# A change to a kernel

A Trainium2 kernel in raw Bass. Each change is traced through the code before it is run; then its result is given, and at the end why.

## The inputs

From the reference program:

~~~python
kernel_name = 'mk_hybrid_d1_jaxref_r4_9d0803'
~~~

The reference program's inputs, by name, type and shape:

~~~text
L0_attn_a_x: float32 [2, 2048, 256]
L0_attn_a_Wq: float32 [256, 256]
L0_attn_a_bq: float32 [256]
L0_attn_a_Wk: float32 [256, 64]
L0_attn_a_bk: float32 [64]
L0_attn_a_Wv: float32 [256, 64]
L0_attn_a_bv: float32 [64]
L0_attn_a_Wo: float32 [256, 256]
L0_attn_a_bo: float32 [256]
L0_attn_b_Wq: float32 [256, 256]
L0_attn_b_Wk: float32 [256, 256]
L0_attn_b_Wv: float32 [256, 256]
L0_attn_b_Wo: float32 [256, 256]
L0_attn_b_Wg1: float32 [256, 16]
L0_attn_b_Wg2: float32 [16, 256]
L0_attn_b_ln_w: float32 [256]
L0_attn_b_ln_b: float32 [256]
L0_ffn_cn_w1: float32 [256, 256]
L0_ffn_cn_b1: float32 [256]
L0_ffn_cn_w2: float32 [256, 128]
L0_ffn_cn_b2: float32 [128]
L0_ffn_cn_w3: float32 [128, 64]
L0_ffn_cn_b3: float32 [64]
L0_ffn_cn_w4: float32 [64, 1]
L0_ffn_cn_b4: float32 [1]
L0_ffn_gc_w1: float32 [256, 128]
L0_ffn_gc_b1: float32 [128]
L0_ffn_gc_w2: float32 [128, 64]
L0_ffn_gc_b2: float32 [64]
L0_ffn_gc_w3: float32 [64, 1]
L0_ffn_gc_b3: float32 [1]
L0_ffn_adaptive_range: float32 [1]
~~~

## The kernel

This version passes the check below. Parts that the changes do not touch are left out, as marked.

~~~python
from contextlib import ExitStack
import numpy as np
import concourse.bass as bass
from concourse import mybir
F32 = mybir.dt.float32
BF16 = mybir.dt.bfloat16
ACT = mybir.ActivationFunctionType
ALU = mybir.AluOpType
AX_X = mybir.AxisListType.X
P = 128
BATCH, SEQ, DIM = 2, 2048, 256
TOKENS = BATCH * SEQ
KT = DIM // P
CH = 512
NCH = TOKENS // CH
HEADS, KV_HEADS, HD = 16, 4, 16
GROUP = HEADS // KV_HEADS
KVD = KV_HEADS * HD
EPS = 1e-5
CPG = SEQ // CH
NKV = BATCH * KV_HEADS
STEPS = NKV * CPG
KTILES = SEQ // P
UNITS = KTILES * GROUP
MAXU = GROUP * (CH // P) * 2
Q_STACK = ((0, 3), (0, 2), (0, 1))
K_STACK = ((0, 3), (1, 2), (2, 1))
ROWS = 6 * HD
ROWS_M = ROWS + 2
STORED = 3 * (KT + 1)
LOADED = 16 * (len(Q_STACK) + len(K_STACK))
BEHIND = 3
GANG = 4
CYCLES = 3
FN = CYCLES * NCH
AHEAD = 16
MAXMM = 2 * MAXU
TURN = 2
GLOBAL_AT = NCH - 4
Y_LAG = 5
LAG = 3
TILES = TOKENS // P
TPB = SEQ // P
HPK = P // HD
def hybrid_block(nc, x, wq, bq, wk, bk, wv, bv, wo, bo, lq, lk, lv, lo, g1, g2, ln_w, ln_b,
                 c1, d1, c2, d2, c3, d3, c4, d4, e1, f1, e2, f2, e3, f3, ar,
                 ident_in, cos_in, sin_in, causal_in, head_in, diag_in, sign_in, out):
    with ExitStack() as ctx:
        def sb(name, shape, dt=F32):
            return ctx.enter_context(nc.sbuf_tensor(name, shape, dt))
        def sem(name):
            return ctx.enter_context(nc.semaphore(name))
        q_scr = nc.dram_tensor("q_scr", [STEPS, GROUP, 3, HD, CH], BF16, kind="Internal").ap()
        k_scr = nc.dram_tensor("k_scr", [NKV, 3, HD, SEQ], BF16, kind="Internal").ap()
        o_scr = nc.dram_tensor("o_scr", [STEPS, GROUP, 32, CH], F32, kind="Internal").ap()
        inv_scr = nc.dram_tensor("inv_scr", [STEPS * GROUP, CH], F32, kind="Internal").ap()
        ps = ctx.enter_context(nc.psum_tensor("ps", [P, 8, CH], F32))
        XT = sb("XT", [P, KT, TOKENS])
        YT = sb("YT", [P, KT, TOKENS])
        ident = sb("ident", [P, P])
        ones = sb("ones", [P, P])
        eps = sb("eps", [P, 1])
        pick = sb("pick", [P, GANG, P])
        wq_s = sb("wq_s", [P, KT, DIM])
        wkk_s = sb("wkk_s", [P, KT, 2 * KVD])
        wv_s = sb("wv_s", [P, KT, KVD])
        wo_s = sb("wo_s", [P, KT, DIM])
        bv_s = sb("bv_s", [P, KVD])
        c1_s = sb("c1_s", [P, KT, DIM])
        c2_s = sb("c2_s", [P, KT, P])
        c3_s = sb("c3_s", [P, 64])
        c4_s = sb("c4_s", [64, P])
        e1_s = sb("e1_s", [P, KT, P])
        e2_s = sb("e2_s", [P, 64])
        e3_s = sb("e3_s", [64, P])
        last_c = sb("last_c", [64, 2])
        lqk_s = sb("lqk_s", [P, KT, 2 * DIM])
        lv_s = sb("lv_s", [P, KT, DIM])
        lo_s = sb("lo_s", [P, KT, DIM])
        g1_s = sb("g1_s", [P, KT, HD])
        g2_s = sb("g2_s", [HD, DIM])
        cos_s = sb("cos_s", [P, TPB, HD // 2])
        sin_s = sb("sin_s", [P, TPB, HD // 2])
        causal = sb("causal", [P, P])
        head = sb("head", [P, HPK])
        diag = sb("diag", [P, HEADS, HD])
        bias = sb("bias", [P, 20])
        BQ, BK, BO, D1, D2, D3, D4, F1, F2, F3, AR, LW, LB, SG = 0, 2, 3, 5, 7, 8, 9, 10, 11, 12, 13, 14, 16, 18
        half_b = sb("half_b", [P, 2])
        coup = sb("coup", [P, 4])
        def col(v):
            return v.rearrange("(p a) -> p a", a=1)
        def tiled(w):
            return w.rearrange("(k p) n -> p k n", p=P)
        weights = [
            (wq_s[:], tiled(wq)),
            (wkk_s[:, :, 0:KVD], tiled(wk)), (wkk_s[:, :, KVD:2 * KVD], tiled(wk)), (wv_s[:], tiled(wv)),
            (bias[0:KVD, BK:BK + 1], col(bk)), (bias[KVD:P, BK:BK + 1], col(bk)),
# ... lines 99 to 133 left out
        WORK = 13 * 1024
        work = sb("work", [P, WORK])
        at = [0]
        def take(*shape, dt=F32):
            n = int(np.prod(shape))
            words = n if dt == F32 else n // 2
            ap = work[:, at[0]:at[0] + words]
            at[0] += words
            assert at[0] <= WORK, at[0]
            if dt != F32:
                ap = ap.bitcast(dt)
            names = "abcd"[:len(shape)]
            return ap.rearrange(f"p ({' '.join(names)}) -> p {' '.join(names)}", **dict(zip(names, shape)))
        qkf = take(2, 3, CH)
        part = take(2, 3, 3, CH, dt=BF16)
        projections_end = at[0]
        at[0] = 0
        kb, qb = take(2, SEQ, dt=BF16), take(2, GROUP, CH, dt=BF16)
        vst = take(2, KTILES, 32)
        prob = take(8, CH)
        assert at[0] >= projections_end
        ka, qa = take(2, SEQ, dt=BF16), take(2, GROUP, CH, dt=BF16)
        at[0] = 0
        a_in, a_inv, den = take(2, KT, CH), take(2, KT, CH), take(CH)
        at[0] = 0
        h1, h2, h3 = take(2, KT, CH), take(2, CH), take(2, CH)
        th, cs, tw = take(NCH, CH), take(2, CH), take(2, KT, CH)
        at[0] = 0
# ... lines 162 to 174 left out
        at[0] = WORK - GANG * KT * CH
# ... lines 176 to 181 left out
        names = """id_ld w_ld consts cols c_dve x_tr x_eva x_evd ln_mean ln_cent ln_sq ln_var ln_std ln_rec ln_out g_var g_std g_rec g_bc
            p_mm p_act p_res p_mid p_low p_val v_ones kb_ones a_mm a_max a_fin a_tr
            nm_hi nm_lo m_ld qk_mm exp_ok pv_mm o_ev v_st den_ld den_inv inv_st o_norm o_mm
            o_res f_csum f_sum f_g f_ga f_cb f_h1 f_a1 f_h2 f_a2 f_h3 f_a3 f_z f_th f_cs f_tw f_up f_out
# ... lines 186 to 188 left out
        S = {n: sem(n) for n in names}
        (id_ld, w_ld, consts, cols, c_dve, x_tr, x_eva, x_evd, ln_mean, ln_cent, ln_sq, ln_var, ln_std, ln_rec, ln_out, g_var, g_std, g_rec, g_bc,
         p_mm, p_act, p_res, p_mid, p_low, p_val, v_ones, kb_ones, a_mm, a_max, a_fin, a_tr,
         nm_hi, nm_lo, m_ld, qk_mm, exp_ok, pv_mm, o_ev, v_st, den_ld, den_inv, inv_st, o_norm, o_mm,
         o_res, f_csum, f_sum, f_g, f_ga, f_cb, f_h1, f_a1, f_h2, f_a2, f_h3, f_a3, f_z, f_th, f_cs, f_tw, f_up, f_out,
         l_hm, l_hg, l_ys, l_qk, l_vg, l_silu, l_v, l_gate, l_rt, l_rope, l_t, l_kt, l_qt, l_qx, l_e, l_em,
         l_o, l_s, l_sx, l_oe, l_ot, l_r, l_bn, l_mv, l_ve, l_rs, l_n, l_y, l_ye, l_w, l_x,
         y_tr, y_eva, y_evd, ) = [S[n] for n in names]
        x_ld, p_st, qa_ld, qb_ld, o_st, o_ld, y_st = (
            [sem(f"{n}{p}") for p in range(2)] for n in ("x_ld", "p_st", "qa_ld", "qb_ld", "o_st", "o_ld", "y_st"))
        def ch(c):
            return slice(c * CH, (c + 1) * CH)
        def kv_of(s):
            return s // (CPG * KV_HEADS) * KV_HEADS + s % KV_HEADS
        def is_tile(m):
            return not isinstance(m, int) or 0 <= m < TILES
# ... lines 205 to 209 left out
                visit(2 * i + 5, 1, 2 * i + 7)
            for n in range(TPB - 2, TPB + 2):
                visit(n, n % 2, n + 2 - TPB)
            with eng.Fori(0, (TPB - 4) // 2) as i:
                visit(2 * i + TPB + 2, 0, 2 * i + 4)
                visit(2 * i + TPB + 3, 1, 2 * i + 5)
            for n in range(TILES - 2, TILES + 2):
                visit(n, n % 2, 0)
        def wait(eng, s, value):
            if not isinstance(value, int) or value > 0:
                eng.wait_ge(s, value)
        block = ctx.enter_context(nc.Block())
        @block.sync
        def _(sp):
            xr = x.rearrange("b (c t p) f -> (b c) p t f", t=4, p=P)
            yr = out.rearrange("b (c t p) f -> (b c) p t f", t=4, p=P)
            sp.dma_start(ident[:], ident_in).then_inc(id_ld, 16)
            share = -(-len(weights) // (NCH - 1))
            for c in range(NCH):
                wait(sp, x_tr, c - 1)
                sp.dma_start(x_row[:, c % 2], xr[c]).then_inc(x_ld[c % 2], 16)
                if c >= 1:
                    for dst, src in weights[(c - 1) * share:c * share]:
                        sp.dma_start(dst, src).then_inc(w_ld, 16)
            def load(q_dst, k_dst, p, s, done):
                done = done[p]
                row = 0
                for first, n in Q_STACK:
                    sp.dma_start(q_dst[row:row + n * HD, p],
                                 q_scr[s, :, 0:n].rearrange("j r d n -> (r d) j n")).then_inc(done, 16)
                    row += n * HD
                row = 0
                for first, n in K_STACK:
                    sp.dma_start(k_dst[row:row + n * HD, p],
                                 k_scr[kv_of(s), first:first + 1].broadcast_to((n, HD, SEQ))).then_inc(done, 16)
                    row += n * HD
            for c in range(NCH):
                b, c4 = c // CPG, c % CPG
                for pt, done in ((0, p_act), (1, p_mid), (2, p_low)):
                    sp.wait_ge(done, c + 1)
                    for kt in range(KT):
                        s = c * KV_HEADS + 2 * kt
                        sp.dma_start(q_scr[s:s + 2, :, pt].rearrange("g j d n -> (g j) d n"),
                                     part[:, c % 2, pt, kt, :]).then_inc(p_st[c % 2], 16)
                    sp.dma_start(k_scr[b * KV_HEADS:(b + 1) * KV_HEADS, pt, :, ch(c4)],
                                 part[0:64, c % 2, pt, 2, :]).then_inc(p_st[c % 2], 16)
                if c == CPG - 1:
                    for p in range(2):
                        sp.wait_ge(p_st[p], 16 * STORED * (c + 1) // 2)
                    for s in (0, 1):
                        load(qa, ka, s, s, qa_ld)
            for p in range(2):
                sp.wait_ge(p_st[p], 16 * STORED * NCH // 2)
            def leave(s, p, more):
                if more:
                    sp.wait_ge(nm_lo, s + 2)
                    for r in range(2):
                        sp.dma_start(qb[ROWS + r:ROWS + r + 1, 1 - p].rearrange("p j n -> p (j n)"),
                                     negm[:, r, :]).then_inc(m_ld, 16)
                sp.wait_ge(o_ev, s + 1)
                sp.dma_start(o_scr[s].rearrange("j r n -> (j r) n"), o_sb[:, p, :]).then_inc(o_st[p], 16)
            def refill(s, p):
                load(qb, kb, p, s + 2, qb_ld)
            def refill_max(s, p):
                sp.wait_ge(a_tr, s + 1)
                load(qa, ka, p, s + 2, qa_ld)
            sp.wait_ge(kb_ones, 2)
            for s in (0, 1):
                load(qb, kb, s, s, qb_ld)
            sp.wait_ge(nm_lo, 1)
            for r in range(2):
                sp.dma_start(qb[ROWS + r:ROWS + r + 1, 0].rearrange("p j n -> p (j n)"), negm[:, r, :]).then_inc(m_ld, 16)
            refill_max(0, 0)
            with sp.Fori(0, STEPS // 2 - 2) as i:
                for p in range(2):
                    leave(2 * i + p, p, True)
                    refill(2 * i + p, p)
                    refill_max(2 * i + p + 1, 1 - p)
            leave(STEPS - 4, 0, True)
            refill(STEPS - 4, 0)
            refill_max(STEPS - 3, 1)
            leave(STEPS - 3, 1, True)
            refill(STEPS - 3, 1)
            leave(STEPS - 2, 0, True)
            leave(STEPS - 1, 1, False)
            for p in range(2):
                sp.wait_ge(o_st[p], 16 * STEPS // 2)
            sp.dma_start(den, o_scr[:, :, HD, :].rearrange("s j n -> (s j) n")).then_inc(den_ld, 16)
            def load_sums(c):
                for kt in range(KT):
                    s = c * KV_HEADS + 2 * kt
                    sp.dma_start(a_in[:, c % 2, kt, :],
                                 o_scr[s:s + 2, :, 0:HD, :].rearrange("g j d n -> (g j) d n")).then_inc(o_ld[c % 2], 16)
            def load_inverses(c):
                for kt in range(KT):
                    r = (c * KV_HEADS + 2 * kt) * GROUP
                    sp.dma_start(a_inv[:, c % 2, kt, :],
                                 inv_scr[r:r + 2 * GROUP, :].rearrange("j (a n) -> j a n", a=1)
                                 .broadcast_to((2 * GROUP, HD, CH))).then_inc(o_ld[c % 2], 16)
            load_sums(0)
            load_sums(1)
            sp.wait_ge(den_inv, 1)
            sp.dma_start(inv_scr, den).then_inc(inv_st, 16)
            sp.wait_ge(inv_st, 16)
            load_inverses(0)
            load_inverses(1)
            for c in range(2, NCH):
                sp.wait_ge(o_mm, c - 1)
                load_sums(c)
                load_inverses(c)
            for c in range(NCH):
                sp.wait_ge(y_eva, c + 1)
                sp.wait_ge(y_evd, c + 1)
                sp.dma_start(yr[c], x_row[:, c % 2]).then_inc(y_st[c % 2], 16)
            for p in range(2):
                sp.wait_ge(y_st[p], 16 * NCH // 2)
        @block.tensor
        def _(pe):
            mm = pe.matmul
            def mean(k, c):
                wait(pe, ln_cent, k * NCH + c - 1)
                for kt in range(KT):
                    m = mm(ps[:, 5 + c % 2, :], ones[:], XT[:, kt, ch(c)], start=kt == 0, stop=kt == KT - 1)
                m.then_inc(ln_mean, 1)
            def variance(k, v):
                pe.wait_ge(ln_sq, k * NCH + v + 1)
                wait(pe, ln_std, k * NCH + v)
                for kt in range(KT):
                    m = mm(ps[:, 7, :], ones[:], sq[:, v % 2, kt, :], start=kt == 0, stop=kt == KT - 1)
                m.then_inc(ln_var, 1)
            def gang_variance(k, g):
                pe.wait_ge(ln_sq, k * NCH + GANG * (g + 1))
                wait(pe, g_std, 2 * (k - 1) + g)
                for kt in range(KT):
                    for j in range(GANG):
                        m = mm(ps[32 * j:32 * j + 32, 7, :], ones[:, 0:32], sq_gang[:, j, kt, :],
                               start=kt == 0, stop=kt == KT - 1)
                m.then_inc(g_var, 1)
            def spread_root(k, c):
                g, j = c // GANG, c % GANG
                pe.wait_ge(g_rec, 2 * (k - 1) + g + 1)
                if c >= 2:
                    pe.wait_ge(ln_out, k * NCH + c - 1)
                mm(ps[:, 3 + c % 2, :], pick[:, j, :], rec[:, g, :], start=True, stop=True).then_inc(g_bc, 1)
            def layer_norm(k, ready, then=None, early=None):
                def means(*chunks):
                    for c in chunks:
                        ready(c)
                        mean(k, c)
                def roots(*chunks):
                    for c in chunks:
                        spread_root(k, c)
                        if then and c >= 2:
                            then(c - 2)
# ... lines 364 to 385 left out
            def project_chunk(c):
                pe.wait_ge(ln_out, c + 1)
                wait(pe, p_act, c)
                wait(pe, p_val, c)
                for n in range(3):
# ... lines 391 to 397 left out
                               start=kt == 0, stop=kt == KT - 1)
                m.then_inc(p_mm, 1)
            pe.wait_ge(x_eva, NCH)
            pe.wait_ge(x_evd, NCH)
            pe.wait_ge(w_ld, 16 * len(weights))
            for c in range(NCH + BEHIND):
                if c < NCH:
                    mean(0, c)
                if 1 <= c <= NCH:
                    variance(0, c - 1)
                if c >= BEHIND:
                    project_chunk(c - BEHIND)
            pe.wait_ge(p_act, NCH)
            pe.wait_ge(p_val, NCH)
            def max_mm(i, p, n):
                s, u, half = 2 * i + p, n // 2, n % 2
                j, qt, hk = u // 8, u // 2 % 4, u % 2
                if n == 0:
                    pe.wait_ge(qa_ld[p], LOADED * (i + 1))
                if n == 2:
                    wait(pe, nm_lo, s)
                if half == 0:
                    wait(pe, a_max, MAXU * s + u - 1)
                m = mm(ps[:, 2 * (u % 2) + half, :], qa[0:ROWS, p, j, qt * P:(qt + 1) * P],
                       ka[0:ROWS, p, (2 * hk + half) * CH:(2 * hk + half + 1) * CH], start=True, stop=True)
                if half == 1:
                    m.then_inc(a_mm, 1)
            def max_transpose(s):
                pe.wait_ge(a_fin, s + 1)
                pe.transpose(ps[0:MAXU // 2, 2, 0:P], mxq[:], ident[:]).then_inc(a_tr, 1)
            def step(i, p, ahead):
                s = 2 * i + p
                def sums(t):
                    pe.wait_ge(exp_ok, UNITS * s + GROUP * (t + 1))
                    if t == 0:
                        pe.wait_ge(v_st, s + 1)
                        wait(pe, o_ev, s)
                    for j in range(GROUP):
                        m = mm(ps[32 * j:32 * j + 32, 7, :], vst[:, p, t, :], prob[:, (GROUP * t + j) % 8, :],
                               start=t == 0, stop=t == KTILES - 1)
                    m.then_inc(pv_mm, 1)
                def maxima(k):
                    n = k + AHEAD
                    if n < MAXMM and ahead >= 1:
                        max_mm(i + p, 1 - p, n)
                    if n >= MAXMM and ahead >= 2:
                        max_mm(i + 1, p, n - MAXMM)
                pe.wait_ge(qb_ld[p], LOADED * (i + 1))
                pe.wait_ge(m_ld, 32 * (s + 1))
                for t in range(KTILES):
                    for j in range(GROUP):
                        u = GROUP * t + j
                        wait(pe, exp_ok, UNITS * s + u - 2)
                        mm(ps[:, 4 + u % 3, :], kb[0:ROWS_M, p, t * P:(t + 1) * P], qb[0:ROWS_M, p, j, :],
                           start=True, stop=True).then_inc(qk_mm, 1)
                        if u == MAXMM - AHEAD + TURN and ahead >= 1:
                            max_transpose(s + 1)
                        maxima(u)
                    if t >= 1:
                        sums(t - 1)
                sums(KTILES - 1)
            for n in range(MAXMM):
                max_mm(0, 0, n)
            max_transpose(0)
            for n in range(AHEAD):
                max_mm(0, 1, n)
            pe.wait_ge(kb_ones, 2)
            step(0, 0, 2)
            step(0, 1, 2)
            with pe.Fori(1, STEPS // 2 - 1) as i:
                step(i, 0, 2)
                step(i, 1, 2)
            step(STEPS // 2 - 1, 0, 1)
            step(STEPS // 2 - 1, 1, 0)
            pe.wait_ge(nm_lo, STEPS)
            for c in range(NCH):
                pe.wait_ge(o_norm, c + 1)
                wait(pe, o_res, c - 1)
                for mt in range(KT):
                    for kt in range(KT):
                        m = mm(ps[:, 2 * (c % 2) + mt, :], wo_s[:, kt, mt * P:(mt + 1) * P], a_in[:, c % 2, kt, :],
                               start=kt == 0, stop=kt == KT - 1)
                m.then_inc(o_mm, 1)
            pe.wait_ge(exp_ok, UNITS * STEPS)
            pe.wait_ge(cols, 3)
            pe.wait_ge(o_ev, STEPS)
            def feed_forward(k, ready):
                base = k * FN
                def global_net(layer):
                    if layer == 0:
                        pe.wait_ge(f_sum, k + 1)
                        for kt in range(KT):
                            m = mm(ps[:, 5, 0:BATCH], e1_s[:, kt, :], gm[:, kt, :], start=kt == 0, stop=kt == KT - 1)
                    else:
                        pe.wait_ge(f_ga, 3 * k + layer)
                    if layer == 1:
                        m = mm(ps[0:64, 6, 0:BATCH], e2_s[:], gh1[:], start=True, stop=True)
                    if layer == 2:
                        m = mm(ps[:, 5, 0:BATCH], e3_s[:], gh2[0:64, :], start=True, stop=True)
                    m.then_inc(f_g, 1)
                def layers(n, c, has):
                    if has(0):
                        if has(-NCH):
                            pe.wait_ge(f_up, base + n - NCH + 1)
                        else:
                            pe.wait_ge(ln_out, (2 * k + 1) * NCH + n + 1)
                        if has(-1):
                            pe.wait_ge(f_a1, base + n)
                        for mt in range(KT):
                            for kt in range(KT):
                                m = mm(ps[:, mt, :], c1_s[:, kt, mt * P:(mt + 1) * P], YT[:, kt, ch(c)],
                                       start=kt == 0, stop=kt == KT - 1)
                        m.then_inc(f_h1, 1)
                    if has(-1):
                        pe.wait_ge(f_a1, base + n)
                        if has(-2):
                            pe.wait_ge(f_a2, base + n - 1)
                        for kt in range(KT):
                            m = mm(ps[:, 2, :], c2_s[:, kt, :], h1[:, (c - 1) % 2, kt, :], start=kt == 0, stop=kt == KT - 1)
                        m.then_inc(f_h2, 1)
                    if has(-2):
                        pe.wait_ge(f_a2, base + n - 1)
                        if has(-3):
                            pe.wait_ge(f_a3, base + n - 2)
                        else:
                            pe.wait_ge(ln_out, (2 * k + 2) * NCH)
                        mm(ps[0:64, 3, :], c3_s[:], h2[:, (c - 2) % 2, :], start=True, stop=True).then_inc(f_h3, 1)
                    if has(-3):
                        pe.wait_ge(f_a3, base + n - 2)
                        if has(-4):
                            pe.wait_ge(f_th, base + n - 3)
                        mm(ps[:, 4, :], c4_s[0:64, :], h3[0:64, (c - 3) % 2, :], start=True, stop=True).then_inc(f_z, 1)
                def first(n):
                    layers(n, n, lambda d: n + d >= 0)
# ... lines 532 to 561 left out
            def gate_inner(c):
                pe.wait_ge(ln_out, 2 * NCH + c + 1)
                wait(pe, l_hg, c - 1)
                for kt in range(KT):
                    m = mm(ps[0:HD, c % 2, :], g1_s[:, kt, :], YT[:, kt, ch(c)], start=kt == 0, stop=kt == KT - 1)
                m.then_inc(l_hm, 1)
# ... lines 568 to 571 left out
            def project_qk(n, p):
                pe.wait_ge(l_ys, n + 1)
                wait(pe, l_silu, n)
                for kt in range(KT):
                    m = mm(ps[:, 0, :], y_st8[:, p, kt, :], lqk_s[:, kt, :], start=kt == 0, stop=kt == KT - 1)
                m.then_inc(l_qk, 1)
            def project_vg(n, p):
                wait(pe, l_v, n)
                wait(pe, l_gate, n)
                for kt in range(KT):
                    mm(ps[:, 1, 0:DIM], y_st8[:, p, kt, :], lv_s[:, kt, :], start=kt == 0, stop=kt == KT - 1)
                mm(ps[:, 1, DIM:2 * DIM], hg_tile[:, p, :], g2_s[:], start=True, stop=True).then_inc(l_vg, 1)
            def turn(n, p):
                pe.wait_ge(l_rope, n + 1)
                wait(pe, l_kt, n)
                wait(pe, l_qt, n)
                wait(pe, l_qx, n)
                wait(pe, l_ye, n - 2)
                for i in range(2 * KT):
                    m = pe.transpose(ps[:, 2, i * P:(i + 1) * P], qk_r[:, p, i * P:(i + 1) * P], ident[:])
                m.then_inc(l_t, 1)
            def energy(n, p, quarter):
                kt, half = quarter // 2, quarter % 2
                if quarter == 0:
                    pe.wait_ge(l_kt, n + 1)
                    pe.wait_ge(l_qx, n + 1)
                wait(pe, l_em, 4 * n + quarter - 1)
                mm(ps[:, 3 + half, :], k_t[:, p, kt, :], q_x[:, kt, 4 * half:4 * half + 4, :],
                   start=True, stop=True).then_inc(l_e, 1)
# ... lines 601 to 619 left out
            def rows(n):
                pe.wait_ge(l_oe, n + 1)
                wait(pe, l_x, n - 1)
                for g in range(4):
                    m = pe.transpose(ps[:, 7, g * P:(g + 1) * P], o_t[:, g * P:(g + 1) * P], ident[:])
                m.then_inc(l_ot, 1)
            def norm_turn(n, p):
                pe.wait_ge(l_n, n + 1)
                turns = min(n + 3, TILES) if isinstance(n, int) else n + 3
                pe.wait_ge(l_kt, turns)
                pe.wait_ge(l_qt, turns)
                pe.wait_ge(l_qx, turns)
                for kt in range(KT):
                    m = pe.transpose(ps[:, 2, kt * P:(kt + 1) * P], o_n[:, p, kt * P:(kt + 1) * P], ident[:])
                m.then_inc(l_y, 1)
            def out_proj(n, p):
                pe.wait_ge(l_ye, n + 1)
                pe.wait_ge(l_r, min(n + 2, TILES) if isinstance(n, int) else n + 2)
                wait(pe, l_x, n)
                for mt in range(KT):
                    for kt in range(KT):
                        m = mm(ps[:, 7, mt * P:(mt + 1) * P], lo_s[:, kt, mt * P:(mt + 1) * P], on_t[:, p, kt, :],
                               start=kt == 0, stop=kt == KT - 1)
                m.then_inc(l_w, 1)
# ... lines 644 to 675 left out
        def _(act):
# ... lines 677 to 680 left out
            def squares(k, c, dst):
                act.wait_ge(ln_cent, k * NCH + c + 1)
                fn(dst, YT[:, :, ch(c)], ACT.Square).then_inc(ln_sq, 1)
            def root(v):
                act.wait_ge(ln_var, v + 1)
                wait(act, ln_rec, v - 1)
                fn(std[:, v % 2, :], ps[:, 7, :], ACT.Sqrt, bias=eps[:]).then_inc(ln_std, 1)
            def layer_norm(k):
                for g in range(NCH // GANG):
                    for j in range(GANG):
                        squares(k, GANG * g + j, sq_gang[:, j])
                    act.wait_ge(g_var, 2 * (k - 1) + g + 1)
                    fn(std[:, g, :], ps[:, 7, :], ACT.Sqrt, bias=eps[:]).then_inc(g_std, 1)
            def high(c):
                p = c % 2
                act.wait_ge(p_mm, c + 1)
                wait(act, p_low, c - 1)
                wait(act, p_st[p], 16 * STORED * (c // 2))
                for n in range(3):
                    b = bias[:, BQ + n:BQ + n + 1]
                    fn(qkf[:, p, n, :], ps[:, n, :], ACT.Identity, bias=b)
                    m = fn(part[:, p, 0, n, :], ps[:, n, :], ACT.Identity, bias=b)
                m.then_inc(p_act, 1)
            def middle(c):
                act.wait_ge(p_res, c + 1)
                act.copy(part[:, c % 2, 1], qkf[:, c % 2]).then_inc(p_mid, 1)
            act.wait_ge(consts, 2)
            act.wait_ge(w_ld, 16 * len(weights))
            for c in range(NCH + BEHIND + 1):
                if c < NCH:
                    wait(act, ln_var, c - 1)
                    squares(0, c, sq[:, c % 2])
                if 1 <= c <= NCH:
                    root(c - 1)
                if BEHIND <= c < NCH + BEHIND:
                    high(c - BEHIND)
                if c >= BEHIND + 1:
                    middle(c - BEHIND - 1)
            def step(i, p):
                s = 2 * i + p
                for t in range(KTILES):
                    for j in range(GROUP):
                        u = GROUP * t + j
                        act.wait_ge(qk_mm, UNITS * s + u + 1)
                        if j == 0:
                            wait(act, pv_mm, KTILES * s + t - 1)
                        fn(prob[:, u % 8, :], ps[:, 4 + u % 3, :], ACT.Exp, scale=HD ** -0.5).then_inc(exp_ok, 1)
                act.wait_ge(pv_mm, KTILES * (s + 1))
                wait(act, o_st[p], 16 * i)
                act.copy(o_sb[:, p, :], ps[:, 7, :]).then_inc(o_ev, 1)
# ... lines 731 to 738 left out
                def global_net(layer):
                    act.wait_ge(f_g, 3 * k + layer + 1)
                    if layer == 0:
                        fn(gh1[:], ps[:, 5, 0:BATCH], ACT.Gelu, bias=bias[:, F1:F1 + 1], scale=1.0 / SEQ).then_inc(f_ga, 1)
                    if layer == 1:
                        fn(gh2[0:64, :], ps[0:64, 6, 0:BATCH], ACT.Gelu, bias=bias[0:64, F2:F2 + 1]).then_inc(f_ga, 1)
                    if layer == 2:
                        fn(gth[:], ps[:, 5, 0:BATCH], ACT.Tanh, bias=half_b[:, 1:2], scale=0.5).then_inc(f_ga, 1)
# ... lines 747 to 778 left out
            def out_rows(c):
                act.wait_ge(y_tr, 2 * c + 1)
                wait(act, y_st[c % 2], 16 * (c // 2))
                act.copy(x_row[:, c % 2, 0:2].rearrange("p a b -> p (a b)"), ps[:, 5 + 2 * c % 3, :]).then_inc(y_eva, 1)
# ... lines 783 to 787 left out
            def queries_keys(n, p):
                act.wait_ge(l_qk, n + 1)
                wait(act, l_rope, n - 1)
                fn(qk_a[:, p, :], ps[:, 0, :], ACT.Silu).then_inc(l_silu, 1)
            def values_gate(n, p):
                act.wait_ge(l_vg, n + 1)
                wait(act, l_s, n - 1)
                fn(v_r[:, p, :], ps[:, 1, 0:DIM], ACT.Copy, scale=0.5).then_inc(l_v, 1)
                wait(act, l_r, n - 1)
                fn(gate[:, p, :], ps[:, 1, DIM:2 * DIM], ACT.Tanh, scale=0.5).then_inc(l_gate, 1)
            def turned(n, p):
                act.wait_ge(l_t, n + 1)
                act.wait_ge(l_qx, n + 1)
                wait(act, l_e, 4 * (n - 1))
                act.copy(k_t[:, p].rearrange("p a b -> p (a b)"), ps[:, 2, KT * P:2 * KT * P]).then_inc(l_kt, 1)
                wait(act, l_o, n - 1)
                act.copy(q_t[:, p].rearrange("p a b -> p (a b)"), ps[:, 2, 0:KT * P]).then_inc(l_qt, 1)
            def affine(n, p):
                act.wait_ge(l_y, n + 1)
                wait(act, l_w, n - 1)
                for kt in range(KT):
                    m = fn(on_t[:, p, kt, :], ps[:, 2, kt * P:(kt + 1) * P], ACT.Identity,
                           bias=bias[:, LB + kt:LB + kt + 1], scale=bias[:, LW + kt:LW + kt + 1])
                m.then_inc(l_ye, 1)
            def pipeline(n, p, place):
                if is_tile(n + 2):
                    queries_keys(n + 2, p)
                if is_tile(n + 1):
                    turned(n + 1, 1 - p)
                    values_gate(n + 1, 1 - p)
                if is_tile(n):
                    act.wait_ge(l_o, n + 1)
                    wait(act, l_ot, n)
                    act.copy(o_t, ps[:, 6, :]).then_inc(l_oe, 1)
                if is_tile(n - 1):
                    affine(n - 1, 1 - p)
            queries_keys(0, 0)
            queries_keys(1, 1)
            turned(0, 0)
            values_gate(0, 0)
            through_tiles(act, pipeline)
            layer_norm(3)
            feed_forward(1)
            for c in range(NCH + LAG - Y_LAG, NCH):
                out_rows(c)
        @block.vector
        def _(dve):
            dve.memset(ones[:], 1.0 / DIM).then_inc(consts, 1)
            dve.memset(eps[:], EPS).then_inc(consts, 1)
            dve.memset(mhalf[:], -0.5).then_inc(consts, 1)
            dve.memset(vals[:, :, :, HD:32], 1.0).then_inc(v_ones, 1)
            for c in range(NCH):
                dve.wait_ge(x_tr, c + 1)
                dve.tensor_copy(XT[:, 1, ch(c)], ps[:, 2 * (c % 2) + 1, :]).then_inc(x_evd, 1)
            def centre(k, c):
                dve.wait_ge(ln_mean, k * NCH + c + 1)
                dve.tensor_tensor(YT[:, :, ch(c)], XT[:, :, ch(c)],
                                  ps[:, 5 + c % 2:6 + c % 2, :].broadcast_to((P, KT, CH)),
                                  ALU.subtract).then_inc(ln_cent, 1)
            def scale(v):
                dve.wait_ge(ln_std, v + 1)
                wait(dve, ln_out, v - 1)
                dve.reciprocal(rec[:, v % 2, :], std[:, v % 2, :]).then_inc(ln_rec, 1)
                dve.wait_ge(ln_sq, v + 1)
                dve.wait_ge(ln_rec, v + 1)
                dve.tensor_tensor(YT[:, :, ch(v)], YT[:, :, ch(v)],
                                  rec[:, v % 2:v % 2 + 1, :].broadcast_to((P, KT, CH)),
                                  ALU.mult).then_inc(ln_out, 1)
            def scale_spread(k, v):
                dve.wait_ge(g_bc, (k - 1) * NCH + v + 1)
                dve.tensor_tensor(YT[:, :, ch(v)], YT[:, :, ch(v)],
                                  ps[:, 3 + v % 2:4 + v % 2, :].broadcast_to((P, KT, CH)),
                                  ALU.mult).then_inc(ln_out, 1)
            def chunk_sum(k, v):
                dve.wait_ge(ln_out, k * NCH + v + 1)
                dve.tensor_reduce(gmc[:, :, v:v + 1], YT[:, :, ch(v)], AX_X, ALU.add).then_inc(f_csum, 1)
            def layer_norm(k, sums):
                def centres(*chunks):
                    for c in chunks:
                        centre(k, c)
                def inverses(g):
                    dve.wait_ge(g_std, 2 * (k - 1) + g + 1)
                    dve.reciprocal(rec[:, g, :], std[:, g, :]).then_inc(g_rec, 1)
                def scales(*chunks):
                    for c in chunks:
                        scale_spread(k, c)
                centres(0, 1, 2, 3, 4, 5)
                inverses(0)
                centres(6, 7)
                scales(0, 1, 2, 3)
                if sums:
                    for v in range(2):
                        chunk_sum(k, v)
                inverses(1)
                for c in range(4, NCH):
                    scales(c)
                    if sums:
                        chunk_sum(k, c - 2)
                if sums:
                    chunk_sum(k, NCH - 2)
                    chunk_sum(k, NCH - 1)
            def residue(c):
                p, b = c % 2, c // CPG
                dve.wait_ge(p_act, c + 1)
                dve.tensor_tensor(qkf[:, p], qkf[:, p], part[:, p, 0], ALU.subtract).then_inc(p_res, 1)
                dve.wait_ge(p_mm, c + 1)
                dve.tensor_tensor(vals[:, b * KV_HEADS:(b + 1) * KV_HEADS, 4 * (c % CPG):4 * (c % CPG) + 4, 0:HD]
                                  .rearrange("p g t d -> p t g d"),
                                  ps[:, 3, 0:4 * KVD].rearrange("p (t g d) -> p t g d", t=4, g=KV_HEADS),
                                  bv_s[:].rearrange("p (a g d) -> p a g d", a=1, g=KV_HEADS).broadcast_to((P, 4, KV_HEADS, HD)),
                                  ALU.add).then_inc(p_val, 1)
            def low(c):
                p = c % 2
                dve.wait_ge(p_mid, c + 1)
                dve.tensor_tensor(part[:, p, 2], qkf[:, p], part[:, p, 1], ALU.subtract).then_inc(p_low, 1)
            dve.wait_ge(x_eva, NCH)
            dve.wait_ge(x_evd, NCH)
            dve.wait_ge(v_ones, 1)
            dve.wait_ge(w_ld, 16 * len(weights))
            for c in range(NCH + BEHIND + 1):
                if c < NCH:
                    centre(0, c)
                if 1 <= c <= NCH:
                    scale(c - 1)
                if BEHIND <= c < NCH + BEHIND:
                    residue(c - BEHIND)
                if c >= BEHIND + 1:
                    low(c - BEHIND - 1)
            dve.tensor_copy(c4_s[:], last_c[:, 0:1].broadcast_to((64, P))).then_inc(cols, 1)
            dve.tensor_copy(e3_s[:], last_c[:, 1:2].broadcast_to((64, P))).then_inc(cols, 1)
            dve.tensor_copy(pick[:], ident[:].rearrange("p (j a n) -> p j a n", j=GANG, a=1)[:, :, :, 0]
                            .broadcast_to((P, GANG, P))).then_inc(cols, 1)
            dve.tensor_scalar(half_b[:, 0:1], bias[:, D4:D4 + 1], 0.5, None, ALU.mult)
            dve.tensor_scalar(half_b[:, 1:2], bias[:, F3:F3 + 1], 0.5, None, ALU.mult)
            dve.tensor_tensor(coup[:, 0:1], bias[:, AR:AR + 1], bias[:, SG:SG + 1], ALU.mult).then_inc(c_dve, 1)
            dve.wait_ge(c_dve, 1)
            dve.tensor_scalar(coup[:, 1:2], coup[:, 0:1], 0.3, None, ALU.mult)
            dve.tensor_scalar(coup[:, 2:3], bias[:, SG:SG + 1], 0.1, None, ALU.mult)
            dve.tensor_scalar(coup[:, 3:4], coup[:, 0:1], 0.7, None, ALU.mult).then_inc(c_dve, 1)
            for p in range(2):
                dve.wait_ge(p_st[p], 16 * STORED * NCH // 2)
            for p in range(2):
                dve.memset(kb[ROWS:ROWS_M, p, :], 1.0).then_inc(kb_ones, 1)
            def maxima(s):
                for u in range(MAXU):
                    dve.wait_ge(a_mm, MAXU * s + u + 1)
                    b = 2 * (u % 2)
                    dve.tensor_reduce(mx[:, u:u + 1], ps[:, b:b + 2, :], mybir.AxisListType.XY, ALU.max).then_inc(a_max, 1)
                dve.wait_ge(a_max, MAXU * (s + 1))
                halves = mx[:].rearrange("p (a b) -> p a b", b=2)
                dve.tensor_tensor(mxq[:], halves[:, :, 0], halves[:, :, 1], ALU.max).then_inc(a_fin, 1)
                dve.wait_ge(a_tr, s + 1)
                wait(dve, m_ld, 32 * s)
                turned = ps[0:MAXU // 2, 2, 0:P]
                dve.tensor_scalar(negm[:, 0, :], turned, -1.0, None, ALU.mult).then_inc(nm_hi, 1)
                dve.wait_ge(nm_hi, s + 1)
                dve.scalar_tensor_tensor(out=negm[:, 1, :], in0=turned, scalar=-1.0, in1=negm[:, 0, :],
                                         op0=ALU.mult, op1=ALU.subtract).then_inc(nm_lo, 1)
            maxima(0)
            with dve.Fori(1, STEPS) as s:
                maxima(s)
            dve.wait_ge(den_ld, 16)
            dve.reciprocal(den, den).then_inc(den_inv, 1)
            for c in range(NCH):
                dve.wait_ge(o_ld[c % 2], 16 * 2 * KT * (c // 2 + 1))
                dve.tensor_tensor(a_in[:, c % 2], a_in[:, c % 2], a_inv[:, c % 2], ALU.mult).then_inc(o_norm, 1)
                if c >= 1:
                    v = c - 1
                    dve.wait_ge(o_mm, v + 1)
                    for kt in range(KT):
                        m = dve.scalar_tensor_tensor(out=XT[:, kt, ch(v)], in0=ps[:, 2 * (v % 2) + kt, :],
                                                     scalar=bias[:, BO + kt:BO + kt + 1], in1=XT[:, kt, ch(v)],
                                                     op0=ALU.add, op1=ALU.add)
                    m.then_inc(o_res, 1)
            dve.wait_ge(o_mm, NCH)
            for kt in range(KT):
                m = dve.scalar_tensor_tensor(out=XT[:, kt, ch(NCH - 1)], in0=ps[:, 2 * ((NCH - 1) % 2) + kt, :],
                                             scalar=bias[:, BO + kt:BO + kt + 1], in1=XT[:, kt, ch(NCH - 1)],
                                             op0=ALU.add, op1=ALU.add)
            m.then_inc(o_res, 1)
            dve.wait_ge(o_res, NCH)
            layer_norm(1, True)
            def feed_forward(k):
                base = k * FN
                dve.wait_ge(f_csum, (k + 1) * NCH)
                dve.tensor_reduce(gm[:], gmc[:].rearrange("p k (b c) -> p k b c", b=BATCH), AX_X, ALU.add).then_inc(f_sum, 1)
                dve.wait_ge(f_ga, 3 * k + 3)
                dve.tensor_scalar(cb[:], gth[:], coup[:, 3:4], coup[:, 2:3], ALU.mult, ALU.add).then_inc(f_cb, 1)
                dve.wait_ge(f_cb, k + 1)
                def update(n, c):
                    p, b = c % 2, c // CPG
                    dve.wait_ge(f_th, base + n + 1)
                    dve.tensor_scalar(cs[:, p, :], th[:, c, :], coup[:, 1:2], cb[:, b:b + 1], ALU.mult, ALU.add).then_inc(f_cs, 1)
                    dve.wait_ge(f_cs, base + n + 1)
                    dve.tensor_tensor(tw[:, p, 0, :], cs[:, p, :], YT[:, 1, ch(c)], ALU.mult)
                    dve.tensor_tensor(tw[:, p, 1, :], cs[:, p, :], YT[:, 0, ch(c)], ALU.mult).then_inc(f_tw, 1)
                    dve.wait_ge(f_tw, base + n + 1)
                    dve.tensor_tensor(YT[:, 0, ch(c)], YT[:, 0, ch(c)], tw[:, p, 0, :], ALU.add)
                    dve.tensor_tensor(YT[:, 1, ch(c)], YT[:, 1, ch(c)], tw[:, p, 1, :], ALU.subtract).then_inc(f_up, 1)
                with dve.Fori(0, CYCLES - 1) as cy:
                    for c in range(NCH):
                        update(cy * NCH + c, c)
                for c in range(NCH):
                    update(FN - NCH + c, c)
                    dve.wait_ge(f_up, base + FN - NCH + c + 1)
                    dve.tensor_tensor(XT[:, :, ch(c)], XT[:, :, ch(c)], YT[:, :, ch(c)], ALU.add).then_inc(f_out, 1)
                    if k == 1 and c >= 2:
                        out_rows(c - 2)
            def out_rows(c):
                dve.wait_ge(y_tr, 2 * c + 2)
                wait(dve, y_st[c % 2], 16 * (c // 2))
                dve.tensor_copy(x_row[:, c % 2, 2:4].rearrange("p a b -> p (a b)"), ps[:, 5 + (2 * c + 1) % 3, :]).then_inc(y_evd, 1)
# ... lines 1000 to 1002 left out
            def halves(ap):
                v = ap.rearrange("p (h a e) -> p h a e", a=2, e=HD // 2)
                return v[:, :, 0, :], v[:, :, 1, :]
            def rope(n, p, t):
# ... lines 1007 to 1017 left out
                dve.wait_ge(l_rt, n + 1)
                dve.tensor_tensor(ra, rt[:, 0], rt[:, 1], ALU.subtract)
                dve.tensor_tensor(rb, rt[:, 2], rt[:, 3], ALU.add).then_inc(l_rope, 1)
            def spread(n, p):
                dve.wait_ge(l_t, n + 1)
                wait(dve, l_e, 4 * n)
                for kt in range(KT):
                    m = dve.tensor_tensor(q_x[:, kt], ps[:, 2, kt * P:(kt + 1) * P].rearrange("p (a n) -> p a n", a=1)
                                          .broadcast_to((P, HPK, P)),
                                          head[:].rearrange("p (h a) -> p h a", a=1).broadcast_to((P, HPK, P)), ALU.mult)
                m.then_inc(l_qx, 1)
            def mask(n, quarter):
                dve.wait_ge(l_e, 4 * n + quarter + 1)
                if quarter == 0:
                    wait(dve, l_o, n)
                dve.tensor_tensor(e_m[:, 4 * quarter:4 * quarter + 4, :],
                                  ps[:, 3 + quarter % 2, :].rearrange("p (h n) -> p h n", h=4),
                                  causal[:].rearrange("p (a n) -> p a n", a=1).broadcast_to((P, 4, P)),
                                  ALU.mult).then_inc(l_em, 1)
            def state(n, reset):
                dve.wait_ge(l_s, n + 1)
                dve.wait_ge(l_o, n + 1)
                if reset:
                    dve.memset(s_x[:, :, 0:HD], 0.0).then_inc(l_sx, 1)
                else:
                    dve.tensor_tensor(s_x[:, :, 0:HD], ps[:, 5, 0:DIM].rearrange("p (h d) -> p h d", h=HEADS),
                                      diag[:], ALU.mult).then_inc(l_sx, 1)
            def gated(n, p):
                dve.wait_ge(l_gate, n + 1)
                dve.wait_ge(l_ot, n + 1)
                dve.scalar_tensor_tensor(out=o_r[:, p, :].rearrange("p (h d) -> p h d", h=HEADS),
                                         in0=gate[:, p, :].rearrange("p (h d) -> p h d", h=HEADS), scalar=1.0,
                                         in1=ps[:, 7, :].rearrange("p (h r) -> p h r", r=32)[:, :, 0:HD],
                                         op0=ALU.add, op1=ALU.mult).then_inc(l_r, 1)
                dve.wait_ge(l_r, n + 1)
                dve.bn_stats(stats[:], o_r[:, p, :]).then_inc(l_bn, 1)
            def variance(n, p):
                dve.bn_aggr(mv[:, p, :], stats[:]).then_inc(l_mv, 1)
                dve.wait_ge(l_mv, n + 1)
                dve.tensor_scalar(var_e[:, p:p + 1], mv[:, p, 1:2], EPS, None, ALU.add).then_inc(l_ve, 1)
            def normalise(n, p):
                wait(dve, l_y, n - 1)
                dve.wait_ge(l_rs, n + 1)
                dve.tensor_scalar(o_n[:, p, :], o_r[:, p, :], mv[:, p, 0:1], rstd[:, p:p + 1],
                                  ALU.subtract, ALU.mult).then_inc(l_n, 1)
            def residual(n):
                dve.wait_ge(l_w, n + 1)
                dve.tensor_tensor(XT[:, :, bass.ds(n * P, P)], XT[:, :, bass.ds(n * P, P)],
                                  ps[:, 7, 0:DIM].rearrange("p (k n) -> p k n", k=KT), ALU.add).then_inc(l_x, 1)
            def pipeline(n, p, place):
                if is_tile(n):
                    for quarter in range(4):
                        mask(n, quarter)
                if is_tile(n - 1):
                    gated(n - 1, 1 - p)
                    dve.wait_ge(l_bn, n)
                if is_tile(n + 1):
                    spread(n + 1, 1 - p)
                if is_tile(n - 1):
                    variance(n - 1, 1 - p)
                if is_tile(n) and is_tile(n + 1):
                    state(n, isinstance(n, int) and n % TPB == TPB - 1)
                if is_tile(n - 1):
                    normalise(n - 1, 1 - p)
                if is_tile(n - 2):
                    residual(n - 2)
                if is_tile(n + 2):
                    rope(n + 2, p, place)
            rope(0, 0, 0)
            rope(1, 1, 1)
            spread(0, 0)
            dve.memset(s_x, 0.0).then_inc(l_sx, 1)
            through_tiles(dve, pipeline)
            dve.wait_ge(l_x, TILES)
            layer_norm(3, True)
            feed_forward(1)
            out_rows(NCH - 2)
            out_rows(NCH - 1)
        @block.gpsimd
        def _(pool):
            pool.wait_ge(p_val, NCH)
            for p in range(2):
                pool.wait_ge(p_st[p], 16 * STORED * NCH // 2)
            def values(s, p):
                wait(pool, pv_mm, KTILES * (s - 1))
                pool.tensor_copy(vst[:, p].rearrange("p t d -> p (t d)"),
                                 vals[:, kv_of(s)].rearrange("p t d -> p (t d)")).then_inc(v_st, 1)
            values(0, 0)
            values(1, 1)
            with pool.Fori(1, STEPS // 2) as i:
                values(2 * i, 0)
                values(2 * i + 1, 1)
            pool.wait_ge(ln_out, 3 * NCH)
            pool.wait_ge(l_hg, NCH)
            def columns(n, p):
                wait(pool, l_vg, n - 1)
                pool.tensor_copy(hg_tile[:, p, :], h_g[:, bass.ds(n * P, P)])
                pool.tensor_copy(y_st8[:, p], YT[:, :, bass.ds(n * P, P)]).then_inc(l_ys, 1)
            def root(n, p):
                pool.wait_ge(l_ve, n + 1)
                wait(pool, l_n, n - 1)
                pool.tensor_tensor(rstd[:, p:p + 1], var_e[:, p:p + 1], mhalf[:], ALU.pow).then_inc(l_rs, 1)
            for n in range(3):
                columns(n, n % 2)
            for n in range(2):
                columns(n + 3, 1 - n % 2)
                root(n, n % 2)
            with pool.Fori(1, TILES // 2 - 2) as i:
                columns(2 * i + 3, 1)
                root(2 * i, 0)
                columns(2 * i + 4, 0)
                root(2 * i + 1, 1)
            for n in range(TILES - 4, TILES):
                if is_tile(n + 3):
                    columns(n + 3, 1 - n % 2)
                root(n, n % 2)
_INS = ['L0_attn_a_x', 'L0_attn_a_Wq', 'L0_attn_a_bq', 'L0_attn_a_Wk', 'L0_attn_a_bk', 'L0_attn_a_Wv',
        'L0_attn_a_bv', 'L0_attn_a_Wo', 'L0_attn_a_bo', 'L0_attn_b_Wq', 'L0_attn_b_Wk', 'L0_attn_b_Wv',
        'L0_attn_b_Wo', 'L0_attn_b_Wg1', 'L0_attn_b_Wg2', 'L0_attn_b_ln_w', 'L0_attn_b_ln_b',
        'L0_ffn_cn_w1', 'L0_ffn_cn_b1', 'L0_ffn_cn_w2', 'L0_ffn_cn_b2', 'L0_ffn_cn_w3', 'L0_ffn_cn_b3',
        'L0_ffn_cn_w4', 'L0_ffn_cn_b4', 'L0_ffn_gc_w1', 'L0_ffn_gc_b1', 'L0_ffn_gc_w2', 'L0_ffn_gc_b2',
        'L0_ffn_gc_w3', 'L0_ffn_gc_b3', 'L0_ffn_adaptive_range']
def shape_constants():
    f = np.float32
    inv_freq = (f(1.0) / f(10000.0) ** (np.arange(0, HD, 2, dtype=f) / f(HD))).astype(f)
    ang = (np.arange(SEQ, dtype=f)[:, None] * inv_freq[None, :]).astype(f)
    feature = np.arange(P)[:, None]
    return {
        "ident": np.eye(P, dtype=f), "cos": np.cos(ang).astype(f), "sin": np.sin(ang).astype(f),
        "causal": np.triu(np.ones((P, P), f)),
        "head": (feature // HD == np.arange(HPK)[None, :]).astype(f),
        "diag": (feature // HD == np.arange(DIM)[None, :] // HD % HPK).astype(f),
        "sign": np.where(feature < 64, 1.0, -1.0).astype(f),
    }
def lay_out(inputs):
    a = {n: np.ascontiguousarray(np.asarray(inputs[n])) for n in _INS}
    w = a["L0_attn_a_Wo"].reshape(GROUP, KV_HEADS, HD, DIM)
    a["L0_attn_a_Wo"] = np.ascontiguousarray(w.transpose(1, 0, 2, 3).reshape(DIM, DIM))
    return a
def kernel(**inputs):
    import numpy as _np
    import concourse.bacc as _bacc
    from concourse import mybir as _mybir
    from concourse.bass_utils import run_bass_kernel_spmd as _run
    nc = _bacc.Bacc("TRN2", target_bir_lowering=False, num_devices=1)
    arrays, args = {}, []
    named = {**lay_out(inputs), **shape_constants()}
    for name, a in named.items():
        arrays[f"in_{name}_dram"] = a
        args.append(nc.dram_tensor(f"in_{name}_dram", a.shape, _mybir.dt.from_np(a.dtype), kind="ExternalInput").ap())
    args.append(nc.dram_tensor("out_0_dram", (BATCH, SEQ, DIM), F32, kind="ExternalOutput").ap())
# ... lines 1169 to 1172 left out
~~~

## The check

Each version is built for the chip and then run in the instruction-level simulator with its race detector on. The run must end, and the outputs must be finite and agree with the reference within bounds. A version can fail by a data race, a semaphore race, a deadlock, NaN or inf, wrong values, a read of memory that it has not written, or a refusal by the build. The simulator fills memory that was never written with NaN and refuses most reads of bytes that still belong to an earlier tile.

## Change 1, to the kernel above

~~~diff
--- before.py
+++ after.py
@@ -29,7 +29,7 @@
 ROWS_M = ROWS + 2
 STORED = 3 * (KT + 1)
 LOADED = 16 * (len(Q_STACK) + len(K_STACK))
-BEHIND = 3
+BEHIND = 2
 GANG = 4
 CYCLES = 3
 FN = CYCLES * NCH
@@ -273,7 +273,6 @@
             def refill_max(s, p):
                 sp.wait_ge(a_tr, s + 1)
                 load(qa, ka, p, s + 2, qa_ld)
-            sp.wait_ge(kb_ones, 2)
             for s in (0, 1):
                 load(qb, kb, s, s, qb_ld)
             sp.wait_ge(nm_lo, 1)
@@ -461,7 +460,7 @@
             max_transpose(0)
             for n in range(AHEAD):
                 max_mm(0, 1, n)
-            pe.wait_ge(kb_ones, 2)
+            pe.wait_ge(kb_ones, 1)
             step(0, 0, 2)
             step(0, 1, 2)
             with pe.Fori(1, STEPS // 2 - 1) as i:
@@ -888,14 +887,14 @@
                     chunk_sum(k, NCH - 1)
             def residue(c):
                 p, b = c % 2, c // CPG
-                dve.wait_ge(p_act, c + 1)
-                dve.tensor_tensor(qkf[:, p], qkf[:, p], part[:, p, 0], ALU.subtract).then_inc(p_res, 1)
                 dve.wait_ge(p_mm, c + 1)
                 dve.tensor_tensor(vals[:, b * KV_HEADS:(b + 1) * KV_HEADS, 4 * (c % CPG):4 * (c % CPG) + 4, 0:HD]
                                   .rearrange("p g t d -> p t g d"),
                                   ps[:, 3, 0:4 * KVD].rearrange("p (t g d) -> p t g d", t=4, g=KV_HEADS),
                                   bv_s[:].rearrange("p (a g d) -> p a g d", a=1, g=KV_HEADS).broadcast_to((P, 4, KV_HEADS, HD)),
                                   ALU.add).then_inc(p_val, 1)
+                dve.wait_ge(p_act, c + 1)
+                dve.tensor_tensor(qkf[:, p], qkf[:, p], part[:, p, 0], ALU.subtract).then_inc(p_res, 1)
             def low(c):
                 p = c % 2
                 dve.wait_ge(p_mid, c + 1)
@@ -924,10 +923,6 @@
             dve.tensor_scalar(coup[:, 1:2], coup[:, 0:1], 0.3, None, ALU.mult)
             dve.tensor_scalar(coup[:, 2:3], bias[:, SG:SG + 1], 0.1, None, ALU.mult)
             dve.tensor_scalar(coup[:, 3:4], coup[:, 0:1], 0.7, None, ALU.mult).then_inc(c_dve, 1)
-            for p in range(2):
-                dve.wait_ge(p_st[p], 16 * STORED * NCH // 2)
-            for p in range(2):
-                dve.memset(kb[ROWS:ROWS_M, p, :], 1.0).then_inc(kb_ones, 1)
             def maxima(s):
                 for u in range(MAXU):
                     dve.wait_ge(a_mm, MAXU * s + u + 1)
@@ -1098,6 +1093,8 @@
             pool.wait_ge(p_val, NCH)
             for p in range(2):
                 pool.wait_ge(p_st[p], 16 * STORED * NCH // 2)
+            pool.memset(kb[ROWS:ROWS_M], 1.0).then_inc(kb_ones, 1)
+            pool.wait_ge(kb_ones, 1)
             def values(s, p):
                 wait(pool, pv_mm, KTILES * (s - 1))
                 pool.tensor_copy(vst[:, p].rearrange("p t d -> p (t d)"),
~~~

### Trace

1. The hunks, in order.
 - `BEHIND` goes 3 → 2: the skew between layer norm and projection in the PE, ACT and DVE loops.
 - SP drops `wait_ge(kb_ones, 2)` before loading `qb, kb`.
 - PE waits `kb_ones` 1 instead of 2.
 - `residue` computes `vals` from PSUM bank 3 (`p_val`) first, then `qkf` (`p_res`).
 - DVE loses two `p_st` waits and two memsets of `kb[ROWS:ROWS_M, p, :]`.
 - Pool gains one memset of `kb[ROWS:ROWS_M]`, with an increment and a wait on `kb_ones`.

2. Does every loop still reach all chunks? PE runs c = 0..9: mean 0..7, variance 0..7, `project_chunk` 0..7. ACT and DVE run 0..10: high/residue 0..7 at c = 2..9, middle/low 0..7 at c = 3..10. All counts reach 8.

3. Can the skew of 2 deadlock? First projection, c = 2: PE `project_chunk(0)` needs `ln_out` 1, from DVE `scale(0)` at c = 1. That needs ACT `root(0)` at c = 1, fed by PE `variance(0, 0)` at c = 1. At c = 6, PE issues mean 6, variance 5, project 4. Project 4 waits `ln_out` 5, `p_act` 4 and `p_val` 4, from DVE c = 5 and ACT c = 5. ACT `high(4)` waits `p_low` 3, from `low(2)` at DVE c = 5. `middle(3)` needs `p_res` 4, from `residue(3)` at DVE c = 5. Last, c = 10: `middle(7)` follows `residue(7)` at 9, then `low(7)`. Every wait points to earlier work; no cycle.

4. Does the reordered `residue` break anything? The value add waits `p_mm` c+1, and PE waits `p_val` before reusing its bank. ACT reads banks 0..2 while DVE reads bank 3, so no shared bank. The subtraction keeps its `p_act` wait. Of chunk c's own signals ACT needs only `p_mm` for `high(c)`, so placing `p_val` first cannot block it. Part of `project_chunk` is left out; its printed final increment covers in-order matmuls.

5. Are `qkf` and `part` reused safely? `high(c)` waits `p_low` c-1, which means `low(c-2)` of the same parity has finished, and waits `p_st[p]` for that parity's stores. These rules do not depend on the skew.

6. SP loads `qa, ka` once chunk 3 is stored, now one round earlier. They occupy words 9216..13311. `qkf` and `part` end at 3072 + 4608 = 7680, so there is no overlap. Could `sq`, whose declaration is not printed, lie there? With the old skew `variance(0, 7)` was already still to run after `low(3)`, so such an alias would have been exposed already; no printed line puts it there. The `x_row` reads precede via `x_eva`/`x_evd`.

7. Pool's new memset: bf16 SBUF, partitions 96..97, shape [2, 2, 2048], both parities at once. Start 96 with two partitions is ordinary, and no PSUM is involved. `kb` is words 0..2047, lying on `qkf`. Last users there: ACT high/middle, DVE residue/low. Pool waits both `p_st` at 16·9·4 = 576. Each store follows `p_low`, which follows `p_mid` and `p_res`. The full DMA counts therefore order the overwrite behind all of them.

8. SP without its wait: `load` fills rows 0..95 (three groups of 48+32+16 for Q, and the same for K). Memset rows are 96..97, so the bytes are disjoint. SP itself still waits both `p_st` first. The `m_ld` writes hit `qb` rows 96..97, words 2048 up, not `kb`.

9. PE readers: the first `kb[0:ROWS_M]` matmul is in `step(0, 0, 2)`, after `wait_ge(kb_ones, 1)`. Exactly one increment exists, on the memset covering both parities, so 1 means everything. Pool's own wait also clears on it. No other wait for 2 is printed.

10. The DVE `p_st` waits are gone: what did they guard? `maxima` needs `a_mm`; PE has waited `p_act` 8 and `p_val` 8 and `qa_ld`. It writes `mx`, `mxq`, `negm`; their declarations are unseen, while the printed attention buffers fill `work` to 13312. ACT's `prob` (words 5120..9215, over `part`) is written after `qk_mm`, after `qb_ld`, after SP's `p_st` waits. Pool's `vst` keeps its own waits. Ordered.

11. Pool neighbours: `values(0, 0)` writes `vst`, words 4096..5119, disjoint from the memset and behind the same waits. `values` needs nothing from PE for s = 0, 1, so Pool cannot stall the PE.

12. No fault survives. The riskiest new access is Pool's write of `kb[ROWS:ROWS_M]` over old `qkf`; `pool.wait_ge(p_st[p], 16 * STORED * NCH // 2)` closes it before, and `pe.wait_ge(kb_ones, 1)` after. The forecast is a pass.

Verdict before the run: it passes the check (chance of passing: 91 in 100).

### Result

The version passed the check.

## Why change 1 passed

A near version failed with a data race:

~~~text
RaceCondition: Serialization hazard (Pool instruction with Q7 core 0 writing SBUF partitions 96-111 then Pool instruction with Q7 core 6 writing SBUF partitions 96-111): the earlier instruction is Pool instruction #6 and engine Pool is only synchronized with Pool instructions through #4 when the current instruction issues; two Q7 cores both reading, or both writing, the same 16 SBUF partitions at the same time can corrupt data and hang the Pool engine (seen on trn2 hardware). Make the Pool engine wait for the earlier instruction's completion before it issues the current one.
Earlier instruction:
[cut]
~~~

From that version to this one:

~~~diff
--- before.py
+++ after.py
@@ -461,5 +461,5 @@
             for n in range(AHEAD):
                 max_mm(0, 1, n)
-            pe.wait_ge(kb_ones, 2)
+            pe.wait_ge(kb_ones, 1)
             step(0, 0, 2)
             step(0, 1, 2)
@@ -1094,6 +1094,6 @@
             for p in range(2):
                 pool.wait_ge(p_st[p], 16 * STORED * NCH // 2)
-            for p in range(2):
-                pool.memset(kb[ROWS:ROWS_M, p, :], 1.0).then_inc(kb_ones, 1)
+            pool.memset(kb[ROWS:ROWS_M], 1.0).then_inc(kb_ones, 1)
+            pool.wait_ge(kb_ones, 1)
             def values(s, p):
                 wait(pool, pv_mm, KTILES * (s - 1))
~~~

The easiest place to break is the start of the Pool queue. `pool.memset(kb[ROWS:ROWS_M], 1.0)` starts at partition 96. The next compute instruction, `values(0, 0)`, copies into `vst[:, p]` from partition 0. Q7 cores are counted from the operand's start, so core 0 serves 96-111 in the memset and core 6 serves them in the copy. The Trainium skill (GPSIMD Engine Reference) states that a core may start the next Pool instruction while others still write the last one's output. The message supplies the deciding rule: two cores both writing the same 16 partitions at once can corrupt data and hang the engine. Disjoint words do not help.

`pool.wait_ge(kb_ones, 1)` keeps it right: the one increment fires when the memset completes, before the copy issues. The near version had `for p in range(2):` with two memsets and no Pool wait before `values`. Its message, core 0 then core 6 on 96-111, fits a memset followed by a copy into `vst`, likely the second memset and `values(0, 0)`, since the listing of the instructions is cut. Synchronization reached only #4, while the earlier instruction is #6. The passing version was run in the simulator; a chip was not run.

The trace in hindsight. The forecast was right, but the reasons miss the real risk. Steps 7 to 9 rightly order the memset's bytes against old `qkf` users and the PE readers, and find them disjoint from the SP loads. Step 7 calls the operand start "ordinary" without asking which core serves partition 96, and step 11 stops at "disjoint from the memset", true of the words but no answer to two cores on partitions 96-111. Step 9 notes "Pool's own wait also clears" without saying what it protects, and step 12 does not name that line. Step 7's "Each store follows `p_low`" is false as worded: SP issues a chunk's `pt` 0 stores after `p_act` and its `pt` 1 stores after `p_mid`, and only the `pt` 2 stores wait for `p_low`. Its conclusion stands, because the full `p_st` counts include those last stores. The numbers in the steps hold. Step 6 left `sq` open and step 10 left `mx`, `mxq` and `negm` open, their declarations being unprinted; the pass shows no race there in the simulator. Step 4 leaned on the partly unprinted `project_chunk`.

To carry over. When a memset on a partition slice with a non-zero start is moved to Pool, map its Q7 cores from that start and check that a completion wait or an explicit drain separates it from other Pool instructions in which a different core writes the same 16 partitions, even where the bytes are disjoint.
